# Modulated transformer block: attention, then top-2 routed gated expert layers

A Trainium2 kernel in raw Bass, and a series of changes to it. Each change is traced through the code, then its result is given.

The kernel runs one program per engine under a block, ordered by named semaphores. Two token passes over 32 tiles compute attention and the routing scores; four engines then build a table of 71 expert tiles with one-hot products accumulated in `bank[7]`. `expert_steps` pipelines those tiles over four engines: the pool engine gathers `rows`, the tensor engine transposes and multiplies, the scalar engine copies and applies `Silu`, the vector engine forms low parts and products, and the pool engine scatter-adds the result. Step s works on tiles s to s-3 at once (the scatter lags 5), with most buffers in two or four slots chosen by `k`. The expert buffers are taken after `r2.rewind(experts_start)` and so share bytes with the routing buffers taken behind that mark.

## The inputs

The reference program's inputs, by name, type and shape:

~~~text
L0_attn_x: float32 [4, 1024, 256]
L0_attn_Wqkv_w: float32 [768, 256]
L0_attn_Wqkv_b: float32 [768]
L0_attn_gn_w: float32 [256]
L0_attn_gn_b: float32 [256]
L0_attn_out_w: float32 [256, 256]
L0_attn_out_b: float32 [256]
L0_ffn_W_A: float32 [8, 64, 256]
L0_ffn_W_B: float32 [8, 512, 64]
L0_ffn_W_up: float32 [8, 512, 256]
L0_ffn_W_down: float32 [8, 256, 512]
L0_c: float32 [4, 256]
L0_wmod: float32 [256, 1536]
~~~

## The kernel

This version passes the check below. Parts that the changes do not touch are left out, as marked.

~~~python
from contextlib import ExitStack
import concourse.bass as bass
from concourse import mybir
P = 128
ALU = mybir.AluOpType
ACT = mybir.ActivationFunctionType
F32 = mybir.dt.float32
F32R = mybir.dt.float32r
I32 = mybir.dt.int32
U32 = mybir.dt.uint32
AX_X = mybir.AxisListType.X
BATCH, SEQ, D = 4, 1024, 256
HEADS = 32
HEAD = D // HEADS
EXPERTS, TOPK, RANK, FF = 8, 2, 64, 512
EPS = 1e-5
GATE_MIN = 0.25
HC = D // P
FC = FF // P
TB = SEQ // P
TILES = BATCH * TB
TOKENS = BATCH * SEQ
ETILES = (TOPK * TOKENS + EXPERTS * (P - 1)) // P
XBUFS = 4
X1BUFS = 8
HALF = (FF + RANK) // 2
UA_W = EXPERTS * HC * 2 * HALF
B_W = EXPERTS * FF
G_W = UA_W + B_W
D_W = EXPERTS * FC * D
G_CHUNK = G_W // TILES
D_CHUNK = D_W // TILES
GBUFS = 4
E_LAG = 3
LOG_P = P.bit_length() - 1
OUT_LAG = E_LAG + 2
EARLY = TILES - TB
GROUP = 4
GROUPS = TOPK * TILES // GROUP
TABLE_BUFS = 4
ROWBUFS = 4
POOL_CONSTS = 8
ZEROS_SET = 4
STAT_MU, STAT_SQ, STAT_SCALE, STAT_SHIFT = 2, 8, 10, 12
ROUTE_CONSTS = 6
class Region:
    def __init__(self, nc, base, end):
        self.nc, self.at, self.end = nc, base, end
    def take(self, name, shape, dt=F32):
        size = 4
        for n in shape[1:]:
            size *= n
        t = self.nc.alloc_sbuf_tensor_at(name, shape, dt, offset=self.at)
        self.at += -(-size // 64) * 64
        assert self.at <= self.end, (name, self.at, self.end)
        return t
    def rewind(self, at):
        self.at = at
def build(nc, x, c_t, wmod, wqkv_t, wq, bq_cols, bkv_row, gn_cols, wo_t, out_b, wg, wd, out):
    h2_dram = nc.dram_tensor("h2_rows", [TOKENS, 2 * D], F32).ap()
    mod_dram = nc.dram_tensor("mod_rows", [BATCH, 4, D], F32).ap()
# ... lines 62 to 64 left out
    with ExitStack() as ctx:
        def sem(name):
            return ctx.enter_context(nc.semaphore(name))
        ps = ctx.enter_context(nc.psum_tensor("ps", [P, 8, 512], F32))
# ... lines 69 to 144 left out
        r2.rewind(regional)
        top = r2.take("top", [P, TILES, 8])
        topi = r2.take("topi", [P, TILES, 8], U32)
        topf = r2.take("topf", [P, TOPK, TILES])
        table = r2.take("table", [P, ETILES])
        dest = r2.take("dest", [P, ETILES], I32)
        token = r2.take("token", [P, ETILES], I32)
        slot_w = r2.take("slot_w", [P, ETILES])
        tile_expert = r2.take("tile_expert", [1, ETILES + 2 * E_LAG], I32)
        experts_start = r2.at
        pick = r2.take("pick", [P, TOPK, TILES, EXPERTS])
        both = r2.take("both", [P, TILES, EXPERTS])
        total = r2.take("total", [P, EXPERTS, TILES])
        cum = r2.take("cum", [P, EXPERTS, TILES])
        zeros = r2.take("zeros", [P, EXPERTS * TILES])
# ... lines 160 to 162 left out
        slot_i = r2.take("slot_i", [P, 3, TOPK * TILES], I32)
        slot_f = r2.take("slot_f", [P, 2, TOPK * TILES])
        small = r2.take("small", [P, 8, EXPERTS])
        small_i = r2.take("small_i", [P, 2, EXPERTS], I32)
        upper = r2.take("upper", [P, P])
        iota_row = r2.take("iota_row", [P, P])
        ones_m = r2.take("ones_m", [P, P])
        value = r2.take("value", [P, TILES + 1])
        values = r2.take("values", [P, TOPK * TILES])
        in_row = r2.take("in_row", [P, TABLE_BUFS, GROUP, P])
        in_col = r2.take("in_col", [P, TABLE_BUFS, GROUP, ETILES])
        col_values = r2.take("col_values", [P, TABLE_BUFS, GROUP, 2, ETILES])
        pad = top[:].rearrange("p t e -> p (t e)")[:, 0:ETILES]
        expert_f = total[:].rearrange("p e t -> p (e t)")[:, 0:ETILES]
        r2.rewind(experts_start)
        tok_ix = r2.take("tok_ix", [P, ROWBUFS], I32)
        dst_ix = r2.take("dst_ix", [P, 2], I32)
        rows = r2.take("rows", [P, ROWBUFS, 2 * D])
        gate = r2.take("gate", [P, 2, D])
        h_hi = r2.take("h_hi", [P, 2, HC, P], F32R)
        h_lo = r2.take("h_lo", [P, 2, HC, P], F32R)
        gh = r2.take("gh", [P, 2, 2, RANK])
        gt = r2.take("gt", [P, 2, P], F32R)
        silu = r2.take("silu", [P, FF])
        act_ = r2.take("act_", [P, 2, FF])
        act_hi = r2.take("act_hi", [P, FC, P], F32R)
# ... lines 189 to 288 left out
        def gram_copies(b):
            g = ps[:, 2 * b:2 * b + 2, :]
            return ((g12[:, b, :], g[:, 0, P:D]), (xs_raw[:, b, 0:1], g[:, 0, D:D + 1]),
                    (xs_raw[:, b, 1:2], g[:, 1, P:P + 1]))
        def gram_scalings(b):
            g = ps[:, 2 * b:2 * b + 2, :]
            return ((gram[:, b, 0, :], g[:, 0, 0:D + 1], sc_cols[:, HC, b:b + 1]),
                    (gram[:, b, 1, P:D + 1], g[:, 1, 0:P + 1], sc_cols[:, HC + 1, b:b + 1]))
        def token_steps(eng, step, lag, alone=1, between={}):
            for t in range(alone * TB):
                step(t // TB, t % TB, lambda n, t=t: t >= n)
                if t in between:
                    between[t]()
            with eng.Fori(alone, BATCH) as b:
                for k in range(TB):
                    step(b, k, lambda n: True)
            for k in range(lag):
                step(BATCH, k, lambda n, k=k: n > k)
                if TILES + k in between:
                    between[TILES + k]()
        def up_banks(par):
            return ps[:, 5 * par:5 * par + 2, :]
        def back(b, k, n):
            return (b, k - n) if k >= n else (b - 1, k - n + TB)
        def table_steps(eng, step):
            for g in range(TABLE_BUFS):
                step(g, g, True, False)
            with eng.Fori(1, GROUPS // TABLE_BUFS - 1) as m:
                for g in range(TABLE_BUFS):
                    step(m * TABLE_BUFS + g, g, False, False)
            for g in range(TABLE_BUFS):
                step(GROUPS - TABLE_BUFS + g, g, False, g == TABLE_BUFS - 1)
        UNROLL = 2 * ROWBUFS
        PEEL = ETILES % UNROLL
        assert PEEL > OUT_LAG
        def expert_steps(eng, step, lag, enter=lambda s, n: None):
            enter(0, PEEL)
            for s in range(PEEL):
                step(s, s % ROWBUFS, lambda n, s=s: s >= n, lambda n, bufs, s=s: (s - n) // bufs)
            with eng.Fori(0, (ETILES - PEEL) // UNROLL) as m:
                enter(m * UNROLL + PEEL, UNROLL)
                for j in range(UNROLL):
                    step(m * UNROLL + (PEEL + j), (PEEL + j) % ROWBUFS, lambda n: True,
                         lambda n, bufs, j=j: m * (UNROLL // bufs) + (PEEL + j - n) // bufs)
            enter(ETILES, lag)
            for s in range(ETILES, ETILES + lag):
                step(s, s % ROWBUFS, lambda n, s=s: s - n < ETILES, lambda n, bufs, s=s: (s - n) // bufs)
        block = ctx.enter_context(nc.Block())
        @block.sync
        def _(sp):
            def first_pass(b, k, have):
                t = b * TB + k
                if have(X1BUFS):
                    sp.wait_ge(xhat_done, t - X1BUFS + 1)
                sp.dma_start(x1_bufs[k % X1BUFS], x_v[:, bass.ds(b, 1), k, :]).then_inc(x1_in[k % X1BUFS], 16)
                if have(GBUFS):
                    sp.wait_ge(wglo_done, t - GBUFS + 1)
                sp.dma_start(stage_g[:, k % GBUFS, :], wg[:, bass.ds(t * G_CHUNK, G_CHUNK)])\
                  .then_inc(wg_in[k % GBUFS], 16)
            def modulation_weights(part):
                w = slice(0, 2 * D) if part == 0 else slice(2 * D, 6 * D)
                sp.dma_start(wmod_sb[:, :, w], wmod[:, :, w]).then_inc(wmod_in, 16)
            def load(dst, src, done):
                return lambda: sp.dma_start(dst[:], src).then_inc(done, 16)
            token_steps(sp, first_pass, 0, 2, {
                3: lambda: modulation_weights(0), 5: load(wqkv_sb, wqkv_t, qkv_in),
                6: load(brow, bkv_row.partition_broadcast(BATCH), qkv_in), 7: load(bq_c, bq_cols, qkv_in),
                8: load(gn_c, gn_cols, attw_in), 9: load(wq_sb, wq, attw_in), 10: load(wo_sb, wo_t, attw_in),
                11: load(outb_bc, out_b.partition_broadcast(P), attw_in), 13: lambda: modulation_weights(1)})
            sp.wait_ge(mod_out, 16)
            for b in range(BATCH):
                sp.dma_start(h2_dram[b * SEQ:(b + 1) * SEQ, D:2 * D], mod_dram[b, 3:4, :].to_broadcast([SEQ, D]))\
                  .then_inc(gb_out, 16)
            sp.dma_start(out[TOKENS:TOKENS + P, :], x[0, 0:P, :]).then_inc(pad_out, 16)
            sp.wait_ge(xhat_done, TILES)
            sp.wait_ge(wglo_done, TILES)
            sp.dma_start(sb_bc[:], mod_dram[:, 1, :].partition_broadcast(P)).then_inc(sb_in, 16)
            def second_pass(b, k, have):
                t = b * TB + k
                if have(6):
                    bo, ko = back(b, k, 6)
                    sp.wait_ge(d_h2, t - 5)
                    sp.dma_start(h2_v[:, bass.ds(bo, 1), ko, :], h2[:, k % 2:k % 2 + 1, :]).then_inc(h2_out[k % 2], 16)
                if have(4):
                    bo, ko = back(b, k, 4)
                    sp.wait_ge(d_x2, t - 3)
                    sp.dma_start(x2_v[:, bass.ds(bo, 1), ko, :], x2buf[:, k % 2:k % 2 + 1, :]).then_inc(x2_out[k % 2], 16)
                if have(0):
                    sp.dma_start(xbuf[:, k % XBUFS:k % XBUFS + 1, :], x_v[:, bass.ds(b, 1), k, :])\
                      .then_inc(x2_in[k % XBUFS], 16)
                if have(0):
                    if have(2):
                        sp.wait_ge(d_wlo, t - 1)
                    sp.dma_start(stage_d[:, k % 2, :], wd[:, bass.ds(t * D_CHUNK, D_CHUNK)])\
                      .then_inc(wd_in[k % 2], 16)
            token_steps(sp, second_pass, 6)
            for i in range(2):
                sp.wait_ge(e_out[i], 16 * ((ETILES - i + 1) // 2))
                sp.wait_ge(h2_out[i], 16 * (TILES // 2))
            for i in range(2):
                sp.wait_ge(x2_out[i], 16 * (TILES // 2))
            sp.wait_ge(gb_out, 16 * BATCH)
            sp.wait_ge(pad_out, 16)
        @block.scalar
        def _(act):
# ... lines 394 to 423 left out
            for b in range(BATCH):
                act.wait_ge(att_pe["g21"], b + 1)
                act.activation(gram[:, b, 1, 0:P], bank[4 + b][:, 0:P], ACT.Copy, scale=sc_cols[:, HC + 1, b:b + 1])
                act.activation(xs_row[0:1, b, :], bank[4 + b][0:1, P:3 * P], ACT.Copy).then_inc(att_ev["g21"], 1)
            for b in range(BATCH):
                act.wait_ge(att_pe["p1"], b + 1)
# ... lines 430 to 439 left out
            for b in range(BATCH):
                act.wait_ge(att_pe["cols"], b + 1)
                act.activation(cols[:, b, :], bank[4 + b][:, 0:6], ACT.Copy).then_inc(att_ev["cols"], 1)
            act.wait_ge(stat_pe, 2)
            act.activation(stat[:, 5, :, :], bank[1][:, 0:BATCH * HC].rearrange("p (b j) -> p b j", b=BATCH),
# ... lines 445 to 483 left out
            def scores(first, last):
                act.wait_ge(d_sum, last)
                act.activation(ssum[:, first:last, :], ssum[:, first:last, :], ACT.Sqrt).then_inc(scores_done, 1)
            token_steps(act, second_pass, 6, 1, {TILES: lambda: scores(0, EARLY)})
            scores(EARLY, TILES)
            act.wait_ge(diff_done, 1)
            act.activation(weight[:, 1, :], weight[:, 0, :], ACT.Exp).then_inc(exp_done, 1)
            def table_values(g, buf, first, last):
                act.wait_ge(cols_done, g + 1)
                for j in range(GROUP):
                    ins = act.activation(col_values[:, buf, j, 0, :], in_col[:, buf, j, :], ACT.Copy,
                                         scale=values[:, bass.ds(g * GROUP + j, 1)])
                ins.then_inc(col_value_done, 1)
            table_steps(act, table_values)
            def expert_step(s, k, have, taken):
                par = k % 2
                o = 1 - par
                if have(2):
                    act.wait_ge(e_g, s - 1)
                    if have(3):
                        act.wait_ge(e_act, s - 2)
                    act.activation(silu[:], bank[2][:, :], ACT.Silu).then_inc(e_silu, 1)
                if have(0):
                    act.wait_ge(e_th, s + 1)
                    if have(2):
                        act.wait_ge(e_up, s - 1)
                    act.activation(h_hi[:, par, :, :], bank[4][:, 0:D].rearrange("p (i q) -> p i q", i=HC), ACT.Copy)\
                       .then_inc(e_hi, 1)
                if have(2):
                    if not have(3):
                        act.wait_ge(route_done, 3)
                    act.wait_ge(e_rows[(k - 2) % ROWBUFS], 16 * (taken(2, ROWBUFS) + 1))
                    if have(4):
                        act.wait_ge(e_ys, s - 3)
                    act.activation(gate[:, par, :], rows[:, (k - 2) % ROWBUFS, D:2 * D], ACT.Copy,
                                   scale=slot_w[:, bass.ds(s - 2, 1)]).then_inc(e_gate, 1)
                if have(1):
                    act.wait_ge(e_tg, s)
                    if have(3):
                        act.wait_ge(e_g, s - 2)
                    act.activation(gt[:, o, :], bank[4][:, D:D + P], ACT.Copy).then_inc(e_gthi, 1)
                if have(2):
                    act.wait_ge(e_ta, s - 1)
                    if have(3):
                        act.wait_ge(e_y, s - 2)
                    act.activation(act_hi[:], bank[3][:, :].rearrange("p (c q) -> p c q", c=FC), ACT.Copy)\
                       .then_inc(e_ahi, 1)
            expert_steps(act, expert_step, E_LAG)
        @block.tensor
        def _(pe):
            def transpose(out_, in_):
                return pe.transpose(out_, in_, ident[0:in_.shape[0], 0:in_.shape[0]])
            def modulation_columns():
                pe.wait_ge(cond_act, 1)
                pe.wait_ge(wmod_in, 16)
                for q in range(2 * HC):
                    for i in range(HC):
                        ins = pe.matmul(bank[6][:, q * BATCH:(q + 1) * BATCH], wmod_sb[:, i, q * P:(q + 1) * P],
                                        cs_sb[:, i, :], start=(i == 0), stop=(i == HC - 1))
                ins.then_inc(mod_prod, 1)
            def biases_q():
                pe.wait_ge(mod_cols, 1)
                pe.wait_ge(qkv_in, 3 * 16)
                for j in range(HC):
                    for i in range(HC):
                        ins = pe.matmul(bank[5][:, j * BATCH:(j + 1) * BATCH], wqkv_sb[:, i, j * P:(j + 1) * P],
                                        sc_cols[:, i, :], start=(i == 0), stop=(i == HC - 1))
                ins.then_inc(bias_prod, 1)
            def biases_kv(i):
                ins = pe.matmul(bank[7][0:BATCH, :], sc_cols[:, i, :], wqkv_sb[:, i, D:3 * D],
                                start=(i == 0), stop=(i == HC - 1))
                if i == HC - 1:
                    ins.then_inc(bias_prod, 1)
            def banks_free():
                pe.wait_ge(mod_cols, 2)
                pe.wait_ge(bias_set, 2)
            def first_pass(b, k, have):
                t = b * TB + k
                xb = xhat[:, k % 2, :]
                pe.wait_ge(xhat_done, t + 1)
                pe.matmul(ps[:, bass.ds(2 * b, 1), 0:D + 1], xb[:, 0:P], xb[:, 0:D + 1],
                          start=(k == 0), stop=(k == TB - 1))
                pe.matmul(ps[:, bass.ds(2 * b + 1, 1), 0:P + 1], xb[:, P:D], xb[:, P:D + 1],
                          start=(k == 0), stop=(k == TB - 1)).then_inc(gram_done, 1)
# ... lines 568 to 641 left out
            for n, (row, step) in enumerate(((1, STAT_MU), (4, STAT_SQ))):
                pe.wait_ge(stat_step, step)
                pe.matmul(bank[n][:, 0:BATCH * HC], headavg[:], stat[:, row, :, :].rearrange("p b j -> p (b j)"),
                          start=True, stop=True).then_inc(stat_pe, 1)
            pe.wait_ge(stat_std, 1)
            pe.wait_ge(stat_step, STAT_SHIFT)
# ... lines 648 to 662 left out
            def three(out_, hi, lo, w_hi, w_lo, first, last):
                pe.matmul(out_, hi, w_hi, start=first, stop=False)
                pe.matmul(out_, hi, w_lo, start=False, stop=False)
                return pe.matmul(out_, lo, w_hi, start=False, stop=last)
# ... lines 667 to 684 left out
                def gates(m):
                    w_hi, w_lo = (w[:, 0:UA_W].rearrange("p (e m c k) -> p m e c k", e=EXPERTS, m=HC, c=2)
                                  [:, m, :, :, FF // 2:HALF] for w in (wg_hi, wg_lo))
                    return three(bank[3 + o][:, :].rearrange("p (e c r) -> p e c r", e=EXPERTS, c=2),
                                 hd_hi[:, o, m, :], hd_lo[:, o, m, :], w_hi, w_lo, m == 0, m == HC - 1)
# ... lines 690 to 705 left out
            picked = both[:].rearrange("p t e -> p (t e)")
            pe.matmul(bank[5][:, 0:TILES * EXPERTS], upper[:], picked, start=True, stop=True)
            pe.matmul(bank[6][:, 0:TILES * EXPERTS], ones_m[:], picked, start=True, stop=True).then_inc(count_pe, 1)
            def table_products(g, buf, first, last):
                pe.wait_ge(rows_done, g + 1)
                pe.wait_ge(col_value_done, g + 1)
                pe.wait_ge(col_weight_done, g + 1)
                for j in range(GROUP):
                    ins = pe.matmul(bank[7][:, 0:2 * ETILES], in_row[:, buf, j, :],
                                    col_values[:, buf, j, :, :].rearrange("p v t -> p (v t)"),
                                    start=(first and buf == 0 and j == 0), stop=(last and j == GROUP - 1))
                ins.then_inc(table_pe, 1)
            table_steps(pe, table_products)
            pe.wait_ge(route_done, 1)
            pe.wait_ge(d_wlo, TILES)
            experts = []
            def load_experts(s, n):
                experts[:] = nc.values_load_multi_w_load_instructions(
                    tile_expert[0:1, bass.ds(s, E_LAG + n)], engines=[mybir.EngineType.PE], min_val=0,
                    max_val=EXPERTS - 1, skip_runtime_bounds_check_because="counts of thresholds among EXPERTS - 1")[1]
            def expert_step(s, k, have, taken):
                par = k % 2
                w_down, _, w_g, w_up = experts[0:E_LAG + 1]
                del experts[0]
                o = 1 - par
                def gate_product():
                    pe.wait_ge(e_gtlo, s)
                    w = bass.ds(w_g * FF + UA_W, FF)
                    pe.matmul(bank[2][:, :], gt[:, o, :], wg_hi[:, w], start=True, stop=False)
                    pe.matmul(bank[2][:, :], gt[:, o, :], wg_lo[:, w], start=False, stop=True).then_inc(e_g, 1)
                if have(0):
                    pe.wait_ge(e_rows[k], 16 * (taken(0, ROWBUFS) + 1))
                    transpose(bank[4][:, 0:P], rows[:, k, 0:P])
                    transpose(bank[4][:, P:D], rows[:, k, P:D]).then_inc(e_th, 1)
                if have(3):
                    pe.wait_ge(e_alo, s - 2)
                    if have(4):
                        pe.wait_ge(e_ys, s - 3)
                    for c in range(FC):
                        w = bass.ds(w_down * (FC * D) + c * D, D)
                        ins = three(bank[7][:, 0:D], act_hi[:, c, :], act_lo[:, c, :], wd_hi[:, w], wd_lo[:, w],
                                    c == 0, c == FC - 1)
                    ins.then_inc(e_y, 1)
                if have(2):
                    pe.wait_ge(e_act, s - 1)
                    for c in range(FC):
                        ins = transpose(bank[3][:, c * P:(c + 1) * P], act_[:, par, c * P:(c + 1) * P])
                    ins.then_inc(e_ta, 1)
                if have(1):
                    pe.wait_ge(e_ghs, s)
                    if have(0):
                        pe.wait_ge(e_lo, s + 1)
                    transpose(bank[4][:, D:D + P], gh[:, o, :, :].rearrange("p a r -> p (a r)")).then_inc(e_tg, 1)
                if have(0):
                    if not have(1):
                        pe.wait_ge(e_lo, s + 1)
                    for c in range(2):
                        for m in range(HC):
                            if have(1) and c == 1 and m == HC - 1:
                                gate_product()
                            w = bass.ds(w_up * (HC * 2 * HALF) + (m * 2 + c) * HALF, HALF)
                            ins = three(up_banks(par)[:, c, 0:HALF], h_hi[:, par, m, :], h_lo[:, par, m, :],
                                        wg_hi[:, w], wg_lo[:, w], m == 0, m == HC - 1)
                    ins.then_inc(e_up, 1)
                elif have(1):
                    gate_product()
            expert_steps(pe, expert_step, E_LAG, load_experts)
        @block.vector
        def _(dve):
            for n, (t_, v) in enumerate(((eps_col, EPS), (ones_col, 1.0))):
                dve.memset(t_[:], v).then_inc(zero_set, 1)
            for i in range(2):
                dve.memset(xhat[:, i, D:D + 1], 1.0).then_inc(zero_set, 1)
            count = {}
            def then(ins, s):
                count[s.name] = count.get(s.name, 0) + 1
                ins.then_inc(s, 1)
                dve.wait_ge(s, count[s.name])
            def modulation_columns():
                dve.wait_ge(mod_prod, 1)
                v = bank[6][:, 0:2 * HC * BATCH].rearrange("p (q b) -> p q b", b=BATCH)
                dve.tensor_copy(sc_cols[:, 0:HC, :], v[:, 0:HC, :]).then_inc(mod_cols, 1)
                dve.tensor_scalar(sc_cols[:, HC:2 * HC, :], v[:, HC:2 * HC, :], 1.0, None, ALU.add).then_inc(mod_cols, 1)
            def biases():
                dve.wait_ge(qkv_in, 3 * 16)
                dve.wait_ge(bias_prod, 2)
                dve.tensor_tensor(bq_all[:], bank[5][:, 0:HC * BATCH].rearrange("p (j b) -> p j b", b=BATCH),
                                  bq_c[:].unsqueeze(2).to_broadcast([P, HC, BATCH]), ALU.add).then_inc(bias_set, 1)
                dve.tensor_tensor(bkv_rows[:], bank[7][0:BATCH, :], brow[:], ALU.add).then_inc(bias_set, 1)
            def first_pass(b, k, have):
                t = b * TB + k
# ... lines 797 to 854 left out
            def spread(col):
                return gn_c[:, col, :].unsqueeze(1).to_broadcast([P, BATCH, HC])
            def heads(n):
                return bank[n][:, 0:BATCH * HC].rearrange("p (b j) -> p b j", b=BATCH)
# ... lines 859 to 879 left out
            for b in range(BATCH):
# ... lines 881 to 886 left out
                dve.wait_ge(att_pe["c0"], b + 1)
                dve.tensor_tensor(c0_bc[:, b, :], bank[4 + b][:, 0:D], outb_bc[:], ALU.add).then_inc(att_ev["c0a"], 1)
                dve.wait_ge(att_ev["c0a"], b + 1)
                dve.tensor_tensor(c0_bc[:, b, :], c0_bc[:, b, :], ga_bc[:, b, :], ALU.mult).then_inc(att_ev["c0"], 1)
            def second_pass(b, k, have):
# ... lines 892 to 901 left out
                if have(6):
                    dve.wait_ge(d_sq, t - 5)
                    dve.tensor_reduce(ssum[:, bass.ds(t - 6, 1), :].rearrange("p t e -> p (t e)"),
                                      bank[3 + i][:, :].rearrange("p (e r) -> p e r", e=EXPERTS),
                                      AX_X, ALU.add).then_inc(d_sum, 1)
                if have(3):
                    dve.wait_ge(d_std, t - 2)
# ... lines 909 to 931 left out
            def best(first, last):
                for t in range(first, last):
                    ins = dve.max(top[:, t, :], ssum[:, t, :])
                ins.then_inc(top_done, 1)
            def best_index(first, last):
                for t in range(first, last):
                    ins = dve.max_index(topi[:, t, :], top[:, t, :], ssum[:, t, :])
                ins.then_inc(top_done, 1)
            def best_early():
                dve.wait_ge(scores_done, 1)
                best(0, EARLY // 2)
            def best_early_index():
                dve.wait_ge(top_done, 1)
                best_index(0, EARLY // 2)
            def best_middle():
                best(EARLY // 2, EARLY)
            def best_middle_index():
                dve.wait_ge(top_done, 3)
                best_index(EARLY // 2, EARLY)
# ... lines 951 to 960 left out
            dve.wait_ge(d_h2, TILES)
            dve.tensor_tensor(weight[:, 0, :], top[:, :, 1], top[:, :, 0], ALU.subtract).then_inc(diff_done, 1)
            dve.memset(zeros[:], 0.0)
            then(dve.tensor_copy(topf[:], topi[:, :, 0:TOPK].rearrange("p t c -> p c t")), route_step)
# ... lines 965 to 968 left out
            then(ins, route_step)
            dve.tensor_tensor(both[:], pick[:, 0, :, :], pick[:, 1, :, :], ALU.add).then_inc(pick_done, 1)
            dve.wait_ge(exp_done, 1)
            then(dve.tensor_scalar(weight[:, 0, :], weight[:, 1, :], 1.0, None, ALU.add), route_step)
# ... lines 973 to 991 left out
            then(dve.scalar_tensor_tensor(out=shift_e, in0=shift_e, scalar=float(P), in1=start, op0=ALU.mult,
                                          op1=ALU.subtract), route_step)
            then(dve.tensor_tensor(cum[:], cum[:], total[:], ALU.subtract), route_step)
            then(dve.tensor_tensor(cum[:], cum[:], shift_e.unsqueeze(2).to_broadcast([P, EXPERTS, TILES]), ALU.add), route_step)
            then(dve.tensor_tensor(slot_m[:], bank[5][:, 0:TILES * EXPERTS].rearrange("p (t e) -> p t e", e=EXPERTS),
                                   cum[:].rearrange("p e t -> p t e"), ALU.add), route_step)
            for c in range(TOPK):
                ins = dve.tensor_tensor(slot_k[:, c, :, :], pick[:, c, :, :], slot_m[:], ALU.mult)
            then(ins, route_step)
            then(dve.tensor_reduce(slot[:], slot_k[:].rearrange("p c t e -> p (c t) e"), AX_X, ALU.add), route_step)
            then(dve.tensor_copy(slot_i[:, 0, :], slot[:]), route_step)
            dve.tensor_scalar(slot_i[:, 1, :], slot_i[:, 0, :], P - 1, None, ALU.bitwise_and)
            then(dve.tensor_scalar(slot_i[:, 2, :], slot_i[:, 0, :], LOG_P, None, ALU.logical_shift_right), route_step)
            then(dve.tensor_copy(slot_f[:], slot_i[:, 1:3, :]), route_step)
            def table_onehots(g, buf, first, last):
                if not first:
                    dve.wait_ge(table_pe, g - TABLE_BUFS + 1)
                for part, width, out_, done in ((1, ETILES, in_col, cols_done), (0, P, in_row, rows_done)):
                    shape = [P, GROUP, width]
                    dve.tensor_tensor(out_[:, buf, :, :], iota_row[:, 0:width].unsqueeze(1).to_broadcast(shape),
                                      slot_f[:, part, bass.ds(g * GROUP, GROUP)].unsqueeze(2).to_broadcast(shape),
                                      ALU.is_equal).then_inc(done, 1)
            table_steps(dve, table_onehots)
            ef = expert_f[0:1, :]
            then(dve.memset(tile_expert[0:1, :], 0), route_step)
            then(dve.tensor_scalar(ef, iota_row[0:1, 0:ETILES], small[0:1, 3, 0:1], None, ALU.is_ge), route_step)
            for e in range(1, EXPERTS - 1):
                then(dve.scalar_tensor_tensor(out=ef, in0=iota_row[0:1, 0:ETILES], scalar=small[0:1, 3, e:e + 1], in1=ef,
                                              op0=ALU.is_ge, op1=ALU.add), route_step)
            then(dve.tensor_copy(tile_expert[0:1, E_LAG:E_LAG + ETILES], ef), route_step)
            dve.wait_ge(table_pe, GROUPS)
            dve.tensor_scalar(token[:], bank[7][:, 0:ETILES], -1.0, 0.0, ALU.add, ALU.max).then_inc(route_done, 1)
            then(dve.tensor_scalar(pad, bank[7][:, 0:ETILES], 0.0, value[:, TILES:TILES + 1],
                                   ALU.is_equal, ALU.mult), route_step)
            dve.scalar_tensor_tensor(out=dest[:], in0=bank[7][:, 0:ETILES], scalar=-1.0, in1=pad,
                                     op0=ALU.add, op1=ALU.add).then_inc(route_done, 1)
            dve.tensor_copy(slot_w[:], bank[7][:, ETILES:2 * ETILES]).then_inc(route_done, 1)
            def expert_step(s, k, have, taken):
                par = k % 2
                o = 1 - par
                if have(1):
                    dve.wait_ge(e_up, s)
                    dve.tensor_copy(gh[:, o, :, :].rearrange("p a (c r) -> p a c r", c=2),
                                    up_banks(o)[:, :, FF // 2:HALF].unsqueeze(1).to_broadcast([P, 2, 2, RANK // 2]))\
                       .then_inc(e_ghs, 1)
                if have(2):
                    dve.wait_ge(e_silu, s - 1)
                    dve.tensor_tensor(act_[:, par, :].rearrange("p (c f) -> p c f", c=2), up_banks(par)[:, :, 0:FF // 2],
                                      silu[:].rearrange("p (c f) -> p c f", c=2), ALU.mult).then_inc(e_act, 1)
                if have(0):
                    dve.wait_ge(e_hi, s + 1)
                    dve.tensor_tensor(h_lo[:, par, :, :], bank[4][:, 0:D].rearrange("p (i q) -> p i q", i=HC),
                                      h_hi[:, par, :, :].bitcast(F32), ALU.subtract).then_inc(e_lo, 1)
                if have(3):
                    dve.wait_ge(e_y, s - 2)
                    dve.wait_ge(e_gate, s - 2)
                    if have(5):
                        dve.wait_ge(e_out[o], 16 * taken(3, 2))
                    dve.tensor_tensor(y[:, o, :], bank[7][:, 0:D], gate[:, o, :], ALU.mult).then_inc(e_ys, 1)
                if have(1):
                    dve.wait_ge(e_gthi, s)
                    half = slice(RANK, 2 * RANK)
                    dve.tensor_tensor(gt[half, o, :], bank[4][half, D:D + P], gt[half, o, :].bitcast(F32), ALU.subtract)\
                       .then_inc(e_gtlo, 1)
                if have(2):
                    dve.wait_ge(e_ahi, s - 1)
                    dve.tensor_tensor(act_lo[:], bank[3][:, :].rearrange("p (c q) -> p c q", c=FC),
                                      act_hi[:].bitcast(F32), ALU.subtract).then_inc(e_alo, 1)
            expert_steps(dve, expert_step, E_LAG)
        @block.gpsimd
        def _(pool):
# ... lines 1063 to 1084 left out
            gates = mod_sb[:, :].rearrange("b (r d) -> b r d", r=4)[:, 0:4:3, :]
            pool.tensor_scalar(row_cb, row_cb, 1.0, None, ALU.add).then_inc(mod_step, 1)
            pool.tensor_scalar(mod_sign[:], gates, 0.0, 2.0, ALU.is_ge, ALU.mult).then_inc(mod_step, 1)
            pool.wait_ge(mod_step, 2)
            pool.tensor_scalar(mod_sign[:], mod_sign[:], -1.0, None, ALU.add).then_inc(mod_step, 1)
            pool.wait_ge(mod_step, 3)
            pool.tensor_tensor(mod_abs[:], mod_sign[:], gates, ALU.mult).then_inc(mod_step, 1)
            pool.wait_ge(mod_step, 4)
            pool.tensor_scalar(mod_abs[:], mod_abs[:], GATE_MIN, None, ALU.max).then_inc(mod_step, 1)
            pool.wait_ge(mod_step, 5)
            pool.tensor_tensor(gates, mod_sign[:], mod_abs[:], ALU.mult).then_inc(mod_step, 1)
# ... lines 1096 to 1106 left out
            def second_pass(b, k, have):
                t = b * TB + k
                i, o = k % 2, 1 - k % 2
                if have(4):
# ... lines 1111 to 1113 left out
                    pool.sem_inc(pool_past, 1)
                    pool.tensor_tensor(hk, hk, sb_bc[:, bass.ds(bo, 1), :], ALU.add).then_inc(d_h2, 1)
                if have(1):
                    bo, ko = back(b, k, 1)
                    xk = xbuf[:, ko % XBUFS:ko % XBUFS + 1, :]
                    pool.wait_ge(d_xhat, t)
                    pool.sem_inc(pool_past, 1)
                    pool.tensor_tensor(xk, xk, c0_bc[:, bass.ds(bo, 1), :], ALU.add).then_inc(d_xc, 1)
                if have(3):
                    if not have(4):
# ... lines 1124 to 1143 left out
            pool.iota(value[:, 0:TILES].rearrange("p (b k) -> p b k", b=BATCH), pattern=[[SEQ, BATCH], [1, TB]], base=1,
                      channel_multiplier=TB, allow_small_or_imprecise_dtypes=True).then_inc(route_pool, 1)
            pool.iota(value[:, TILES:TILES + 1], pattern=[[0, 1]], base=TOKENS + 1, channel_multiplier=1,
                      allow_small_or_imprecise_dtypes=True).then_inc(route_pool, 1)
            def table_weights(g, buf, first, last):
                pool.wait_ge(cols_done, g + 1)
                pool.sem_inc(pool_past, 1)
                w = weight[:].rearrange("p c t -> p (c t)")[:, bass.ds(g * GROUP, GROUP)]
                pool.tensor_tensor(col_values[:, buf, :, 1, :], in_col[:, buf, :, :],
                                   w.unsqueeze(2).to_broadcast([P, GROUP, ETILES]), ALU.mult)\
                    .then_inc(col_weight_done, 1)
            table_steps(pool, table_weights)
            pool.wait_ge(route_done, 1)
            pool.wait_ge(gb_out, 16 * BATCH)
            pool.wait_ge(pad_out, 16)
            def expert_step(s, k, have, taken):
                par = k % 2
                if have(0):
                    if have(ROWBUFS):
                        pool.wait_ge(e_gate, s - ROWBUFS + 1)
                        pool.wait_ge(e_th, s - ROWBUFS + 1)
                    ix = tok_ix[:, k:k + 1]
                    pool.tensor_copy(ix, token[:, bass.ds(s, 1)]).then_inc(e_tix, 1)
                    pool.wait_ge(e_tix, s + 1)
                    pool.sem_inc(pool_past, 1)
                    pool.indirect_dma_start(rows[:, k, :], None, h2_dram, bass.IndirectOffsetOnAxis(ap=ix, axis=0))\
                        .then_inc(e_rows[k], 16)
                if have(OUT_LAG):
                    o = 1 - par
                    pool.wait_ge(e_ys, s - OUT_LAG + 1)
                    if have(OUT_LAG + 1):
                        pool.wait_ge(e_out[par], 16 * (taken(OUT_LAG + 1, 2) + 1))
                    if not have(OUT_LAG + 1):
                        pool.wait_ge(route_done, 2)
                    ix = dst_ix[:, o:o + 1]
                    pool.tensor_copy(ix, dest[:, bass.ds(s - OUT_LAG, 1)]).then_inc(e_dix, 1)
                    pool.wait_ge(e_dix, s - OUT_LAG + 1)
                    pool.sem_inc(pool_past, 1)
                    pool.indirect_dma_start(out, bass.IndirectOffsetOnAxis(ap=ix, axis=0), y[:, o, :], None,
                                            compute_op=ALU.add).then_inc(e_out[o], 16)
            expert_steps(pool, expert_step, OUT_LAG)
def kernel(**inputs):
    import numpy as np
    import concourse.bacc as bacc
    from concourse.bass_utils import run_bass_kernel_spmd
    a = {n.removeprefix("L0_"): np.asarray(v) for n, v in inputs.items()}
    def halves(m):
        return np.ascontiguousarray(m.reshape(-1, P, m.shape[-1]).transpose(1, 0, 2))
    w_a = a["ffn_W_A"].transpose(2, 0, 1).reshape(HC, P, EXPERTS, 2, RANK // 2).transpose(1, 2, 0, 3, 4)
    w_b = a["ffn_W_B"].transpose(2, 0, 1).reshape(RANK, -1)
    w_up = a["ffn_W_up"].transpose(2, 0, 1).reshape(HC, P, EXPERTS, 2, FF // 2).transpose(1, 2, 0, 3, 4)
    w_ua = np.concatenate([w_up, w_a], axis=4).reshape(P, -1)
    w_down = a["ffn_W_down"].transpose(2, 0, 1).reshape(FC, P, EXPERTS, D).transpose(1, 2, 0, 3).reshape(P, -1)
    arrays = {
        "x": a["attn_x"],
# ... lines 1199 to 1212 left out
    for name, v in arrays.items():
        arrays[name] = v = np.ascontiguousarray(v)
        args[name] = nc.dram_tensor(f"in_{name}", v.shape, mybir.dt.from_np(v.dtype), kind="ExternalInput").ap()
    args["out"] = nc.dram_tensor("out_0", (TOKENS + P, D), F32, kind="ExternalOutput").ap()
# ... lines 1217 to 1220 left out
~~~

## The check

Each version is built for the chip and then run in the instruction-level simulator with its race detector on. The run must end, and the outputs must be finite and agree with the reference within bounds. A version can fail by a data race (a PSUM bank conflict among them), a semaphore race, a deadlock, NaN or inf, wrong values, a read of memory that it has not written, or a refusal by the build. The simulator fills memory that was never written with NaN and refuses most reads of bytes that still belong to an earlier tile.

## Change 1, to the kernel above

~~~diff
--- before.py
+++ after.py
@@ -517,17 +517,17 @@
                         act.wait_ge(e_ys, s - 3)
                     act.activation(gate[:, par, :], rows[:, (k - 2) % ROWBUFS, D:2 * D], ACT.Copy,
                                    scale=slot_w[:, bass.ds(s - 2, 1)]).then_inc(e_gate, 1)
-                if have(1):
-                    act.wait_ge(e_tg, s)
-                    if have(3):
-                        act.wait_ge(e_g, s - 2)
-                    act.activation(gt[:, o, :], bank[4][:, D:D + P], ACT.Copy).then_inc(e_gthi, 1)
                 if have(2):
                     act.wait_ge(e_ta, s - 1)
                     if have(3):
                         act.wait_ge(e_y, s - 2)
                     act.activation(act_hi[:], bank[3][:, :].rearrange("p (c q) -> p c q", c=FC), ACT.Copy)\
                        .then_inc(e_ahi, 1)
+                if have(1):
+                    act.wait_ge(e_tg, s)
+                    if have(3):
+                        act.wait_ge(e_g, s - 2)
+                    act.activation(gt[:, o, :], bank[4][:, D:D + P], ACT.Copy).then_inc(e_gthi, 1)
             expert_steps(act, expert_step, E_LAG)
         @block.tensor
         def _(pe):
@@ -725,14 +725,14 @@
                     max_val=EXPERTS - 1, skip_runtime_bounds_check_because="counts of thresholds among EXPERTS - 1")[1]
             def expert_step(s, k, have, taken):
                 par = k % 2
-                w_down, _, w_g, w_up = experts[0:E_LAG + 1]
+                w_down, w_g, _, w_up = experts[0:E_LAG + 1]
                 del experts[0]
                 o = 1 - par
-                def gate_product():
-                    pe.wait_ge(e_gtlo, s)
+                if have(2):
+                    pe.wait_ge(e_gtlo, s - 1)
                     w = bass.ds(w_g * FF + UA_W, FF)
-                    pe.matmul(bank[2][:, :], gt[:, o, :], wg_hi[:, w], start=True, stop=False)
-                    pe.matmul(bank[2][:, :], gt[:, o, :], wg_lo[:, w], start=False, stop=True).then_inc(e_g, 1)
+                    pe.matmul(bank[2][:, :], gt[:, par, :], wg_hi[:, w], start=True, stop=False)
+                    pe.matmul(bank[2][:, :], gt[:, par, :], wg_lo[:, w], start=False, stop=True).then_inc(e_g, 1)
                 if have(0):
                     pe.wait_ge(e_rows[k], 16 * (taken(0, ROWBUFS) + 1))
                     transpose(bank[4][:, 0:P], rows[:, k, 0:P])
@@ -761,14 +761,10 @@
                         pe.wait_ge(e_lo, s + 1)
                     for c in range(2):
                         for m in range(HC):
-                            if have(1) and c == 1 and m == HC - 1:
-                                gate_product()
                             w = bass.ds(w_up * (HC * 2 * HALF) + (m * 2 + c) * HALF, HALF)
                             ins = three(up_banks(par)[:, c, 0:HALF], h_hi[:, par, m, :], h_lo[:, par, m, :],
                                         wg_hi[:, w], wg_lo[:, w], m == 0, m == HC - 1)
                     ins.then_inc(e_up, 1)
-                elif have(1):
-                    gate_product()
             expert_steps(pe, expert_step, E_LAG, load_experts)
         @block.vector
         def _(dve):
~~~

The change moves the scalar engine's `gt` copy behind the `act_hi` copy, and the gate matmuls to the start of the tensor engine's next step, with `gt[:, par, :]` and `w_g` from another window position. Two things are to be checked: whether `w_g` names the expert of the tile held in `gt[:, par, :]`, and whether the waits on `e_gtlo`, `e_g`, `e_ta` and `e_tg` form no cycle.

`load_experts(s, n)` loads from position s of `tile_expert`, which holds tile t at `E_LAG + t`, with `E_LAG` = 3. With one `del experts[0]` per step, the four names in step s are tiles s-3, s-2, s-1 and s, and `w_g` is now s-2. Scalar step s-1 wrote tile s-2 into `gt[:, o, :]`, and its `o` equals step s's `par`. Expert and tile agree.

In step s the gate matmuls wait for `e_gtlo` s-1, which needs `e_gthi` s-1 from scalar step s-1. That step waits for `e_g` s-2, `e_ta` s-2, `e_y` s-3 and `e_tg` s-1, all raised by tensor step s-1. `e_g` then reaches s-1 ahead of the tensor engine's wait on `e_act` s-1, which needs it through `e_silu`. Every wait points backwards, so no cycle forms.

Gate matmuls run in steps 2 to 72, giving 71 counts, the last one awaited. `e_gtlo` also puts both `gt` reads of `bank[4]` before the next row transposes, and the earlier `e_act` s-2 puts the previous `Silu` before `bank[2]` is rewritten.

Verdict: it passes the check.

Result: the version passed the check.

## Change 2, to the kernel above

~~~diff
--- before.py
+++ after.py
@@ -510,8 +510,6 @@
                     act.activation(h_hi[:, par, :, :], bank[4][:, 0:D].rearrange("p (i q) -> p i q", i=HC), ACT.Copy)\
                        .then_inc(e_hi, 1)
                 if have(2):
-                    if not have(3):
-                        act.wait_ge(route_done, 3)
                     act.wait_ge(e_rows[(k - 2) % ROWBUFS], 16 * (taken(2, ROWBUFS) + 1))
                     if have(4):
                         act.wait_ge(e_ys, s - 3)
~~~

The change removes the scalar engine's `wait_ge(route_done, 3)` ahead of its first `gate` activation. Two things are to be checked: whether the remaining waits order the vector engine's write of `slot_w` before the scalar engine reads it as a scale, and whether they order the first write of `gate` after the last use of the routing buffers that share its bytes.

The vector engine issues `dve.tensor_copy(slot_w[:], bank[7][:, ETILES:2 * ETILES])` before its `expert_steps`. Behind it come step 0's `h_lo`, step 1's `gh` and `h_lo`, and the `gt` subtraction that raises `e_gtlo` to 1. The subtraction's SBUF output starts at partition 64 and that of the `h_lo` before it at partition 0; by the Trainium skill's VectorE page, an op whose output starts in another quadrant than the last one is held until every earlier Vector op has finished. `gate_product` in tensor step 1 waits for `e_gtlo` 1 and raises `e_g` to 1. Scalar step 2 must pass `act.wait_ge(e_g, s - 1)`, a wait for 1, before its `gate` activation. `slot_w` is written by then.

`gate` lies behind `r2.rewind(experts_start)` and shares bytes with routing buffers. `dve.wait_ge(table_pe, GROUPS)` awaits all 16 groups, and each group's matmuls waited for `rows_done`, `col_value_done` and `col_weight_done`. The one-hots, scalar values, pool weights and tensor reads are therefore over when it passes. The read of `value` for `pad` follows on the vector engine and is awaited through `route_step` ahead of the `slot_w` copy. The same chain through `e_gtlo` and `e_g` puts the first `gate` write after all of them.

Verdict: it passes the check.

Result: the version passed the check.

## Change 3, on top of change 1

~~~diff
--- before.py
+++ after.py
@@ -172,8 +172,7 @@
         in_row = r2.take("in_row", [P, TABLE_BUFS, GROUP, P])
         in_col = r2.take("in_col", [P, TABLE_BUFS, GROUP, ETILES])
         col_values = r2.take("col_values", [P, TABLE_BUFS, GROUP, 2, ETILES])
-        pad = top[:].rearrange("p t e -> p (t e)")[:, 0:ETILES]
-        expert_f = total[:].rearrange("p e t -> p (e t)")[:, 0:ETILES]
+        pad, expert_f = (total[:].rearrange("p e t -> p (e t)")[:, n * ETILES:(n + 1) * ETILES] for n in range(2))
         r2.rewind(experts_start)
         tok_ix = r2.take("tok_ix", [P, ROWBUFS], I32)
         dst_ix = r2.take("dst_ix", [P, 2], I32)
@@ -321,16 +320,13 @@
         UNROLL = 2 * ROWBUFS
         PEEL = ETILES % UNROLL
         assert PEEL > OUT_LAG
-        def expert_steps(eng, step, lag, enter=lambda s, n: None):
-            enter(0, PEEL)
+        def expert_steps(eng, step, lag):
             for s in range(PEEL):
                 step(s, s % ROWBUFS, lambda n, s=s: s >= n, lambda n, bufs, s=s: (s - n) // bufs)
             with eng.Fori(0, (ETILES - PEEL) // UNROLL) as m:
-                enter(m * UNROLL + PEEL, UNROLL)
                 for j in range(UNROLL):
                     step(m * UNROLL + (PEEL + j), (PEEL + j) % ROWBUFS, lambda n: True,
                          lambda n, bufs, j=j: m * (UNROLL // bufs) + (PEEL + j - n) // bufs)
-            enter(ETILES, lag)
             for s in range(ETILES, ETILES + lag):
                 step(s, s % ROWBUFS, lambda n, s=s: s - n < ETILES, lambda n, bufs, s=s: (s - n) // bufs)
         block = ctx.enter_context(nc.Block())
@@ -510,8 +506,6 @@
                     act.activation(h_hi[:, par, :, :], bank[4][:, 0:D].rearrange("p (i q) -> p i q", i=HC), ACT.Copy)\
                        .then_inc(e_hi, 1)
                 if have(2):
-                    if not have(3):
-                        act.wait_ge(route_done, 3)
                     act.wait_ge(e_rows[(k - 2) % ROWBUFS], 16 * (taken(2, ROWBUFS) + 1))
                     if have(4):
                         act.wait_ge(e_ys, s - 3)
@@ -718,15 +712,11 @@
             table_steps(pe, table_products)
             pe.wait_ge(route_done, 1)
             pe.wait_ge(d_wlo, TILES)
-            experts = []
-            def load_experts(s, n):
-                experts[:] = nc.values_load_multi_w_load_instructions(
-                    tile_expert[0:1, bass.ds(s, E_LAG + n)], engines=[mybir.EngineType.PE], min_val=0,
-                    max_val=EXPERTS - 1, skip_runtime_bounds_check_because="counts of thresholds among EXPERTS - 1")[1]
             def expert_step(s, k, have, taken):
                 par = k % 2
-                w_down, w_g, _, w_up = experts[0:E_LAG + 1]
-                del experts[0]
+                _, (w_down, w_g, _, w_up) = nc.values_load_multi_w_load_instructions(
+                    tile_expert[0:1, bass.ds(s, E_LAG + 1)], engines=[mybir.EngineType.PE], min_val=0,
+                    max_val=EXPERTS - 1, skip_runtime_bounds_check_because="counts of thresholds among EXPERTS - 1")
                 o = 1 - par
                 if have(2):
                     pe.wait_ge(e_gtlo, s - 1)
@@ -765,7 +755,7 @@
                             ins = three(up_banks(par)[:, c, 0:HALF], h_hi[:, par, m, :], h_lo[:, par, m, :],
                                         wg_hi[:, w], wg_lo[:, w], m == 0, m == HC - 1)
                     ins.then_inc(e_up, 1)
-            expert_steps(pe, expert_step, E_LAG, load_experts)
+            expert_steps(pe, expert_step, E_LAG)
         @block.vector
         def _(dve):
             for n, (t_, v) in enumerate(((eps_col, EPS), (ones_col, 1.0))):
~~~

The change places `pad` and `expert_f` in slices of `total`, loads the expert indices in each tensor-engine step instead of through `load_experts`, and removes the scalar engine's wait on `route_done`. Two things are to be checked: whether the scalar engine's first read of `slot_w` is ordered after its write, and whether the gathers into `rows` are ordered after the last read of `pad`.

The `slot_w` copy stands before the vector engine's `expert_steps`; the `gt` subtraction of step 1, held until the earlier Vector ops finish because its output starts at partition 64, raises `e_gtlo` to 1. The gate matmuls at the start of tensor step 2 wait for that 1 and raise `e_g`. Scalar step 2 waits for `e_g` 1 before its `gate` activation, so `slot_w` is written without the removed wait. The per-step load of `tile_expert` positions s to s+3 gives tiles s-3 to s, so the names keep their tiles.

`pad` is the first 71 columns of `total`. With `pick` at 2048 bytes and `both` at 1024, it lies at bytes 3072 to 3355 behind `experts_start`. `rows` begins at 128 with 2048 bytes a slot, so slot 1, bytes 2176 to 4223, contains it.

The pool engine starts on `route_done` 1, raised by the `token` op. The vector engine writes `pad` and reads it for `dest` only after that op. Pool step 1 has no `e_gate` or `e_th` wait, so its gather into `rows[:, 1, :]` is unordered against that read: a data race.

Verdict: it fails with a data race.

Result: the version failed with a data race.

~~~text
RaceCondition: Single-core race (core 0)
WRITE(rows_142) without proper synchronization with prior op READ(total_122) which is DVE instruction #626, but this WRITE is only synchronized with DVE instructions through #624. The current op is SDMA packets on SWDGE queue 0 (qPoolDynamic) engines 0,1,2,3,4,5,6,7,8,9,10,11,12,13,14,15 (#8 on engine 0).
Prior Instruction I-5928 : DVE TensorScalarPtr wait:S[route_step]>=34 out=[dt.int32@dest_116_set:[[71, 128], [1, 71]]] in=[dt.float32@ps_set+3584:[[4096, 128], [1, 71]], -1, dt.float32@total_122_set:[[256, 128], [1, 71]]] op0=AluOpType.add reverse0=False op1=AluOpType.add reverse1=False apply_transpose=False is_tensor_scalar_addr=False is_scalar_tensor_tensor=True is_tensor_tensor_scan=False negate_second_output=False  update:S[route_done]++1
[cut]
~~~
